# Attention layer with grouped key heads and routed low-rank experts

A Trainium2 kernel in raw Bass, and a series of changes to it. Each change is traced through the code, then its result is given.

The work is cut into 96 entries: key and value projections, queries, output projection, and two groups of eight for the experts, with attention run between the products of the query entries and of the first two output entries. Each entry is a block product made from seven smaller products; SP loads `staged`, GpSimd or VectorE forms its sums, ScalarE, or GpSimd where `pool_rounds` is true, rounds each slot into `s_hi` and VectorE keeps the remainder in `s_lo`. The other operand is held for a whole set of entries in `t_hi` and `t_lo`, filled from `t_raw` or from a tile loaded ahead. TensorE multiplies high by high, high by low and low by high into banks 0 to 3, from which ScalarE and VectorE take the results. All order between engines comes from hand-written semaphore waits, and `Plan` computes many of their counts.

## The inputs

The reference program's inputs, by name, type and shape:

~~~text
x: float32 [16, 128, 1024]
ctx_4096: float32 [16, 128, 1024]
mask_1x1xSxS2_ff0: float32 [1, 1, 128, 128]
g_xattn: float32 [1]
g_ffn: float32 [1]
L0_xattn_q_proj_w: float32 [4096, 1024]
L0_xattn_k_proj_w: float32 [1024, 1024]
L0_xattn_v_proj_w: float32 [1024, 1024]
L0_xattn_o_proj_w: float32 [1024, 4096]
L0_xattn_q_norm_w: float32 [128]
L0_xattn_k_norm_w: float32 [128]
L0_ffn_A: float32 [64, 16, 1024]
L0_ffn_B: float32 [64, 1024, 16]
L0_ffn_Wr: float32 [64, 1024]
~~~

## The kernel

This version passes the check below. Parts that the changes do not touch are left out, as marked.

~~~python
import concourse.bass as bass
from concourse import mybir
from contextlib import ExitStack
FP32 = mybir.dt.float32
FP32R = mybir.dt.float32r
ALU = mybir.AluOpType
ACT = mybir.ActivationFunctionType
AX = mybir.AxisListType
P = 128
S = 128
BATCHES = 16
HIDDEN = 1024
HALF = 512
HEADS, KV_HEADS, HEAD_DIM = 32, 8, 128
EXPERTS, RANK, TOPK = 64, 16, 16
EPS = 1e-5
LOWEST = -3.0e38
PAIRS = 8
SEVEN = (0, 1, 2, 3, 4, 5, 6)
BANK_OF = (0, 1, 2, 3, 0, 2, 3)
KV0, QA0, O0, A0, B0, ENTRIES = 0, 16, 48, 80, 88, 96
class Entry:
# ... lines 23 to 36 left out
TAUS = 10
TOKEN_SETS = (2, 3)
AHEAD_SETS, AHEAD = (5, 6, 7), (0, 1, 2, 3)
LAST_AHEAD_SET = 9
FIRST_AHEAD_SETS = (1, 2)
FILL_POSITIONS = (2, 4, 5, 6, 7, 8, 9)
FILL_POSITIONS_AHEAD = (1, 2, 3, 4, 7, 8, 9)
class Plan:
# ... lines 45 to 88 left out
    def a_order(self, e):
# ... lines 90 to 92 left out
        return SEVEN if entry.ks else ()
    def t_fill(self, t, k):
        return 7 * t + self.t_order[t].index(k) + 1
    def next(self, e):
        e += 1
        while e < ENTRIES and not self.entries[e].ks:
            e += 1
        return e if e < ENTRIES else None
# ... lines 101 to 130 left out
class Declared:
    def __init__(self, nc, arrays):
        def arg(name):
            return nc.dram_tensor(f"in_{name}", arrays[name].shape, FP32, kind="ExternalInput").ap()
        def scratch(name, *shape):
            return nc.dram_tensor(name, shape, FP32).ap()
# ... lines 137 to 148 left out
        self.y = nc.dram_tensor("out_y", (BATCHES, S, HIDDEN), FP32, kind="ExternalOutput").ap()
# ... lines 150 to 170 left out
def build(nc, d):
    with ExitStack() as ctx:
        program(nc, d, Plan(), [ctx.enter_context(nc.psum_tensor(f"bank{i}", [P, 512], FP32)) for i in range(8)],
                lambda name: ctx.enter_context(nc.semaphore(name)), ctx)
def program(nc, d, plan, bank, sem, ctx):
# ... lines 176 to 288 left out
    CONSTS = 5
    GATE_STEPS = 10
# ... lines 291 to 294 left out
    def finish_start(i):
        return plan.beat0[O0 + 25 + i]
# ... lines 297 to 304 left out
    GATED_AT = {2: (0, 1), 4: (2,), 5: (3,)}
    COLUMNS_AT = {4: (0, 1), 6: (2,), 7: (3,)}
    COPIED_AT = {5: (0, 1), 7: (2,), 8: (3,)}
    OUT_AT = {8: (0,)}
# ... lines 309 to 312 left out
    COMBOS = ((2, 0), (3, 2), (0, 0), (1, 1))
    ADDED = ((2, 2, True), (3, 3, True), (0, 3, False), (1, 0, False))
# ... lines 315 to 328 left out
    def loads_up_to(q):
        return (q - 24) // 2 + 1
    def loaded_ahead(tau, k):
        return tau in AHEAD_SETS and k in AHEAD or tau in FIRST_AHEAD_SETS and k == 0 or tau == LAST_AHEAD_SET and k == 0
    def ahead_tile(tau, k):
        return first_ahead if tau in FIRST_AHEAD_SETS else last_ahead if tau == LAST_AHEAD_SET else ahead[k]
    def t_loads(tau, k):
# ... lines 336 to 339 left out
    def summed_at_turn(e):
        return plan.first_of_set[entries[e].tau] == e and entries[e].tau in (1, 2, 5, 6, 7, 8, 9) or e == B0 + 1
    def pair_of_output(i):
        return 7 - i
    RESULT = ((1, 1), (0, 0), (0, 1), (1, 0))
    @block.sync
    def _(sp):
# ... lines 347 to 352 left out
        def refill(e, k):
            tau = entries[e].tau
            if plan.last_of_set[tau] != e or tau + 1 == TAUS:
                return
            tau += 1
            if loaded_ahead(tau, k):
                return
            sp.wait_ge(prod, plan.prod[e, k])
            if tau in (2, 3):
                if k == (1 if tau == 2 else 0):
                    sp.wait_ge(xt_out, 64 * (tau - 1))
                src = d.xt[tau - 2, k].rearrange("a p c -> p a c")
            else:
                src = weights(tau, k)
            sp.dma_start(t_raw[k][:, :, :], src).then_inc(t_in[k], 16)
        def load_first_ahead(tau):
            if tau == 1:
                sp.wait_ge(t0_combo, 4)
                src = weights(1, 0)
            else:
                sp.wait_ge(t_lo_done, plan.t_fill(1, 0))
                sp.wait_ge(xt_out, 64)
                src = d.xt[0, 0].rearrange("a p c -> p a c")
            sp.dma_start(first_ahead[:, :, :], src).then_inc(first_ahead_in, 16)
        def load_last_ahead():
            sp.wait_ge(ft_out, 128)
            sp.dma_start(last_ahead[:, :, :], weights(LAST_AHEAD_SET, 0)).then_inc(last_ahead_in, 16)
        def load_ahead(tau, k):
# ... lines 381 to 386 left out
            else:
                sp.wait_ge(t_lo_done, plan.t_fill(tau - 1, k))
            src = weights(tau, k)
            sp.dma_start(ahead[k][:, :, :], src).then_inc(ahead_in[k], 16)
        def stage(e, before):
            if before is not None:
                sp.wait_ge(s_lo_done, plan.fill[before, plan.a_order(before)[-1]])
            if e < QA0:
                src = d.ctx[e % 8]
            elif e < O0:
                src = d.w_q[(e - QA0) % 16]
            elif e < A0:
                c, i = (e - O0) // 8, pair_of(e - O0)
                pieces = 4 * (16 * (i // 4) + 4 * c + 4)
                for w in range(2):
                    sp.wait_ge(ot_out[w], 16 * (pieces // 2))
                src = d.heads[i, c].rearrange("p b h q -> p b (h q)")
            elif e < B0:
                i = e - A0
                sp.wait_ge(ft_out, 16 * (i + 1))
                src = d.x2t[pair_of_output(i)]
            else:
                i = e - B0
                sp.wait_ge(h_out, 16 * (i + 1))
                src = d.gated[pair_of_output(i)]
            sp.dma_start(staged[:, 0:7:3, :], src[:, 0:3, :]).then_inc(st_in, 16)
            sp.dma_start(staged[:, 4, :], src[:, 3, :]).then_inc(st12_in, 16)
# ... lines 414 to 418 left out
        def values_out(e, w):
            if w:
                sp.wait_ge(taken[3], plan.after[e, 3])
            else:
                sp.wait_ge(taken[2], plan.after[e, 5])
            out = d.values[(e % 8) // 4, w, 4 * (e // 8):4 * (e // 8) + 4, :, e % 4, :].rearrange("g t d -> t g d")
            sp.dma_start(out, vt[w][:, :, :]).then_inc(v_out[w], 16)
        def combo_copy(e, second):
            if combo_step(e, second) and combo_step(e, second)[1] < 4:
                which, step = combo_step(e, second)
                to, frm = COMBOS[step]
                sp.dma_start(d.combos[which, to], d.sets[which, frm]).then_inc(combo_copied[to], 16)
# ... lines 431 to 435 left out
        def columns_out(u):
            sp.wait_ge(xo_pool, 2 * u + 2)
            sp.dma_start(d.xt[u // 4, :, u % 4].rearrange("k p c -> p k c"), xo[:, :, :, :].rearrange("p k b q -> p k (b q)")).then_inc(xt_out, 16)
# ... lines 439 to 448 left out
        def group_keys(y, blk):
            if y:
                sp.wait_ge(s_done, 8 * y - 2 if blk else 8 * y)
            else:
                sp.wait_ge(t_lo_done, plan.t_fill(2, 0))
            for w in range(2):
                if y == 0 and blk:
# ... lines 456 to 476 left out
        def finish(beat):
            for f, at in finishing(beat):
                e, p = O0 + 24 + f, 7 - f
                if at == (5 if f == 6 else 1):
                    sp.wait_ge(taken[0], plan.after[e, 4])
                    sp.wait_ge(taken[2], plan.after[e, 5])
                    sp.wait_ge(taken[3], plan.after[e, 6])
                    sp.wait_ge(o_sum, parts_added(24 + f))
                    for w in range(2):
                        sp.dma_start(d.x2[tiles(p)[w]], acc[f % 2][:, 2 * w:2 * w + 2, :].rearrange("p c q -> p (c q)")).then_inc(f_out[f % 2], 16)
                if at == 9:
                    sp.wait_ge(fo_act, 4 * f + 4)
                    sp.dma_start(d.x2t[p], xo2[:, :, :]).then_inc(ft_out, 16)
        def router_weights_in():
            sp.wait_ge(t_lo_done, ahead_free())
            sp.dma_start(rw_raw[:, :, :, :], d.w_r).then_inc(rw_in, 16)
        def gated_out(beat):
            for i, t in tiles_at(beat, OUT_AT):
                sp.wait_ge(hc_copied, 4 * i + 4)
                sp.dma_start(d.gated[pair_of_output(i)], gc[:, :, :]).then_inc(h_out, 16)
        def rows2_in(i):
            b = i % 2
            if i == 0:
                sp.wait_ge(t_lo_done, plan.t_fill(LAST_AHEAD_SET, 0))
                sp.wait_ge(f_out[0], 128)
                sp.wait_ge(f_out[1], 128)
            if i == 1:
                sp.wait_ge(hc_done, 28)
            if i >= 2:
                sp.wait_ge(y_out[b], 32 * (i // 2))
            for w in range(2):
                sp.dma_start(yr[b][w][:, :], d.x2[tiles(pair_of_output(i))[w]]).then_inc(x2_in[b], 16)
        def y_rows_out(i, w):
            sp.wait_ge(y_set, 3 * i + 2 + w)
            if w == 0:
                sp.wait_ge(taken[0], plan.after[B0 + i, 4])
            sp.dma_start(d.y[tiles(pair_of_output(i))[w]], yr[i % 2][w][:, :]).then_inc(y_out[i % 2], 16)
        b_in = [d.sets[0, b].rearrange("p (k c) -> p k c", k=4) for b in range(4)]
        stage(0, None)
        sp.dma_start(t_raw[0][:, :, :], b_in[0]).then_inc(t_in[0], 16)
        sp.dma_start(t_raw[4][:, :, :], b_in[1]).then_inc(t_in[4], 16)
        sp.dma_start(t_raw[1][:, :, :], b_in[2]).then_inc(b12_in, 16)
        sp.dma_start(b11_again[:, :, :], b_in[0]).then_inc(again_in[0], 16)
        sp.dma_start(t_raw[5][:, :, :], b_in[3]).then_inc(t_in[5], 16)
        sp.dma_start(b21_again[:, :, :], b_in[1]).then_inc(again_in[1], 16)
        sp.dma_start(nw[:, :], d.norm_w).then_inc(const_in, 16)
        sp.dma_start(gates_in[:, :], d.gates).then_inc(const_in, 16)
        sp.dma_start(eps[:, :], d.eps).then_inc(const_in, 16)
        sp.dma_start(ident[:, :], d.ident).then_inc(const_in, 16)
        sp.dma_start(mask[:, :], d.mask).then_inc(const_in, 16)
        rows_in(0)
        rows_in(1)
        for e in range(KV0, QA0):
            for j in SEVEN:
                if j == 1:
                    stage(e + 1, e)
                refill(e, entries[e].ks[j])
                if j == 3:
                    values_out(e, 1)
                    if e:
                        keys_out(e - 1, 0)
                if j == 4 and 1 <= e < 15:
                    rows_in(e + 1)
                if j == 6 and e:
                    keys_out(e - 1, 1)
                if j == 5:
                    values_out(e, 0)
                if j == 2:
                    combo_copy(e, False)
                if j == 3 and e in (5, 12):
                    load_first_ahead(1 if e == 5 else 2)
                if j == 6 and e and e % 2 == 0:
                    columns_out(e // 2 - 1)
        for n in range(34):
            e = QA0 + n
            for r in range(4):
                if r == 1:
                    stage(plan.next(e), e)
                for k in ((0,), (1, 2), (3, 4), (5, 6))[r]:
                    refill(e, k)
                heads_out(4 * (n - 2) + r - 1)
                if r == 0 and n % 2 and n < 32:
                    group_keys(n // 2, 0)
                if r == 0 and n % 2 == 0 and 2 <= n < 33:
                    group_values(n // 2 - 1, 0)
                if r == 2 and n % 2 == 0 and n < 32:
                    group_keys(n // 2, 1)
                if r == 2 and n % 2 and n < 32:
                    group_values(n // 2, 1)
                if n == 0 and r == 1:
                    keys_out(15, 0)
                if n == 0 and r == 3:
                    columns_out(7)
                    keys_out(15, 1)
                if r in (1, 3):
                    combo_copy(e, r == 3)
                if 18 <= n < 26 and r == 0:
                    sums_start(n - 18)
        heads_out(127)
        for q in range(2, 32):
            e = O0 + q
            for j in SEVEN:
                if j == 3 and q < 24 and 3 <= q % 8 < 7:
                    load_ahead(5 + q // 8, q % 8 - 3)
                if j == 4 and q == 25:
                    router_weights_in()
                if j == 1:
                    stage(e + 1, e)
                refill(e, j)
                if j == (3 if q < 24 else 5) and 23 <= q < 31:
                    sums_in(q + 1)
                finish(plan.beat0[e] + j)
        for e in range(A0, B0):
            for j in SEVEN:
                gated_out(plan.beat0[e] + j)
                if j == 1:
                    stage(e + 1, e)
                refill(e, j)
                finish(plan.beat0[e] + j)
                if e == A0 + 3 and j == 4:
                    load_last_ahead()
                if e == B0 - 1 and j == 6:
                    rows2_in(0)
        for i in range(PAIRS):
            e = B0 + i
            for j in SEVEN:
                gated_out(plan.beat0[e] + j)
                if j == 1 and i < PAIRS - 1:
                    stage(e + 1, e)
                if j == 1 and i:
                    y_rows_out(i - 1, 1)
                if j == 4 and i < PAIRS - 1:
                    rows2_in(i + 1)
                if j == 6:
                    y_rows_out(i, 0)
        y_rows_out(PAIRS - 1, 1)
        for b in range(2):
            sp.wait_ge(y_out[b], 32 * 4)
    @block.tensor
    def _(pe):
        def part(e, k, at):
            entry, out = entries[e], bank[BANK_OF[k]]
            if at == 0:
                pe.wait_ge(s_lo_done, plan.fill[e, k])
                if plan.first_of_set[entry.tau] == e:
                    pe.wait_ge(t_lo_done, plan.t_fill(entry.tau, k))
                if plan.before[e, k]:
                    pe.wait_ge(taken[BANK_OF[k]], plan.before[e, k])
            w = k
            cols = slice(at * P, at * P + P)
            start = k < 4 and at == 0
            out, high, low = out[:, :], t_hi[k][:, at, :], t_lo[k][:, at, :]
            if entry.tau in TOKEN_SETS:
                out = out.rearrange("p (a c) -> p a c", a=4)
                high = t_hi[k][:, :, at * P:at * P + P]
                low = t_lo[k][:, :, at * P:at * P + P]
            nc.tensor.matmul(out, s_hi[w][:, cols], high, start=start, stop=False, skip_group_check=True)
            nc.tensor.matmul(out, s_hi[w][:, cols], low, start=False, stop=False, skip_group_check=True)
            done = nc.tensor.matmul(out, s_lo[w][:, cols], high, start=False, stop=at == 3, skip_group_check=True)
            if at == 3:
                done.then_inc(prod, 1)
        def product(e, k):
            for at in range(4):
                part(e, k, at)
        def key_columns(e, w):
            n = 2 * e + w
            pe.wait_ge(k_scaled, n + 1)
            if e:
                pe.wait_ge(kt_copied, n - 1)
            for g in range(4):
                done = nc.tensor.transpose(bank[4 + w][:, g * P:g * P + P], kn[w][:, g, :], ident[:, :])
            done.then_inc(kt_done, 1)
        def x_columns(t, half):
            u = t // 2
            if half == 0:
                pe.wait_ge(x_norm, t + 1)
                if t % 2:
                    pe.wait_ge(xo_act, 3 * u + 1)
                elif u:
                    pe.wait_ge(xo_dve, 2 * u)
            elif t % 2:
                pe.wait_ge(xo_act, 3 * u + 2)
            elif u:
                pe.wait_ge(xo_act, 3 * u)
            for i in range(4):
                at = (4 * half + i) * P
                done = nc.tensor.transpose(bank[6 + half][:, i * P:i * P + P], xr[t % 2][:, at:at + P], ident[:, :])
            done.then_inc(xt_done, 1)
        def query_rows(i):
            q, j = i // 4, i % 4
            k = (3, 5, 4, 6)[j]
            pe.wait_ge(taken[BANK_OF[k]], plan.after[QA0 + q, k])
            if i:
                pe.wait_ge(q_squared, i)
            else:
                pe.wait_ge(kt_copied, 32)
            for b in range(4):
                done = nc.tensor.transpose(bank[4][:, b * S:b * S + S], qt[j][:, b, :], ident[:, :])
            done.then_inc(qt_done, 1)
# ... lines 676 to 693 left out
        def weighted_values(w):
# ... lines 695 to 702 left out
            for i in range(2):
                a, out = 2 * (r % 2) + i, bank[7][:, i * 256:i * 256 + 256].rearrange("p (h q) -> p h q", h=2)
                heads = slice(2 * pair, 2 * pair + 2)
                nc.tensor.matmul(out, v_hi[blk][:, a, :], pt_hi[:, heads, a, :], start=True, stop=False)
                nc.tensor.matmul(out, v_hi[blk][:, a, :], pt_lo[:, heads, a, :], start=False, stop=False)
                done = nc.tensor.matmul(out, v_lo[blk][:, a, :], pt_hi[:, heads, a, :], start=False, stop=True)
            done.then_inc(pv_done, 1)
        def row_columns(i, w):
# ... lines 711 to 714 left out
            for half in range(2):
# ... lines 716 to 718 left out
                for c in range(4):
                    at = (4 * half + c) * P
                    done = nc.tensor.transpose(bank[b][:, c * P:c * P + P], rows[:, at:at + P], ident[:, :])
                done.then_inc(ft_done, 1)
        def finish(beat):
            for i, at in finishing(beat):
                if at == 5:
                    row_columns(i, 0)
                if at == 7:
                    row_columns(i, 1)
        def router(i):
            out = bank[score_banks(i)[0]][:, 0:2 * S].rearrange("p (b q) -> p b q", b=2)
            pe.wait_ge(s_lo_done, plan.fill[A0 + i, 6])
            if i == 0:
                pe.wait_ge(rw_lo_done, 1)
# ... lines 734 to 737 left out
            for half in range(2):
                for at in range(4):
                    cols = slice(at * P, at * P + P)
                    high, low = (s[:, 4 * half:4 * half + 3:2, cols] for s in (s_hi_all, s_lo_all))
                    nc.tensor.matmul(out, rw_hi[:, half, at, :], high, start=half == 0 and at == 0, stop=False)
                    nc.tensor.matmul(out, rw_hi[:, half, at, :], low, start=False, stop=False)
                    done = nc.tensor.matmul(out, rw_lo[:, half, at, :], high, start=False, stop=half == 1 and at == 3)
            done.then_inc(rt_done, 1)
        def score_rows(i):
            b = score_banks(i)[1]
            pe.wait_ge(rt_copied, i + 1)
            if i < 2:
                pe.wait_ge(fo_act, 28 + 2 * i)
            else:
                pe.wait_ge(gate_step, GATE_STEPS * (i - 1) + 1)
            for w in range(2):
                done = nc.tensor.transpose(bank[b][:, w * P:w * P + P], sct[:, w * S:w * S + S], ident[:, :])
            done.then_inc(st_done, 1)
        def rank_columns(beat):
            for i, t in tiles_at(beat, COLUMNS_AT):
                n = 4 * i + t
                pe.wait_ge(h_gated, n + 1)
                if n < 2:
                    pe.wait_ge(fo_act, 31 + n)
                else:
                    pe.wait_ge(hc_copied, n - 1)
                for c in range(4):
                    done = nc.tensor.transpose(bank[6 + t % 2][:, c * P:c * P + P], ring[4 * (i % 2) + t][:, c * P:c * P + P], ident[:, :])
                done.then_inc(hc_done, 1)
        def spare_products(n):
            pe.wait_ge(s_lo_done, plan.fill[0, 6])
            for _ in range(n):
                nc.tensor.matmul(bank[7][:, :], s_hi[6][:, 0:P], t_hi[0][:, 0, :], start=True, stop=True)
        for e in range(KV0, QA0):
            for j, k in enumerate(entries[e].ks):
                if e == 0 and k in (1, 2):
                    spare_products(10 if k == 1 else 5)
                product(e, k)
                if e and j == 0 and e == 1:
                    pe.wait_ge(const_in, 16 * CONSTS)
                if e and j == 2:
                    key_columns(e - 1, 0)
                    x_columns(e - 1, 0)
                if e and j == 3:
                    x_columns(e - 1, 1)
                if e and j == 5:
                    key_columns(e - 1, 1)
        for n in range(34):
            e = QA0 + n
            for r in range(4):
                i = 4 * (n - 1) + r
                if 0 <= i < 128:
                    query_rows(i)
                if n == 0 and r == 2:
                    key_columns(15, 0)
                    x_columns(15, 0)
                    x_columns(15, 1)
                if n == 0 and r == 3:
                    key_columns(15, 1)
                for t in range(7 * r, 7 * r + 7):
                    part(e, t // 4, t % 4)
                    if t % 7 == 2:
                        if 0 <= i < 128:
                            scores(i)
                        if 0 <= i - 2 < 128:
                            probs_columns(i - 2)
                    if t % 7 == 4 and n >= 2:
                        weighted_values(4 * (n - 2) + r)
        for e in range(O0 + 2, A0):
            for j in SEVEN:
                product(e, j)
                finish(plan.beat0[e] + j)
        for e in range(A0, B0):
            for j in SEVEN:
                product(e, j)
                finish(plan.beat0[e] + j)
                rank_columns(plan.beat0[e] + j)
                if j == 3:
                    router(e - A0)
                if j == 4:
                    score_rows(e - A0)
        for e in range(B0, ENTRIES):
            for j in SEVEN:
                product(e, j)
# ... lines 822 to 829 left out
    def before_next(e, j):
        order, count = plan.a_order(plan.next(e)) if plan.next(e) else (), len(entries[e].ks)
        first = count - 3 if plan.last_of_set[entries[e].tau] == e else count - 2
        return {first: order[:2], first + 1: order[2:4]}.get(j, ())
    def after_start(e, j):
        if e == 0:
            return ()
        return {0: (4, 5), 1: (6,)}.get(j, ())
    def pool_rounds(e):
        return QA0 < e <= O0 + 2
    SLOT_BEATS = ((0, 1), (2, 3), (4, 5), (6,))
    @block.scalar
    def _(act):
        def fill_t(beat):
            for tau, k in plan.t_due.get(beat, ()):
                if loaded_ahead(tau, k):
                    act.wait_ge(prod, plan.prod[plan.last_of_set[tau - 1], k])
                    if tau in FIRST_AHEAD_SETS:
                        act.wait_ge(first_ahead_in, 16 * tau)
                    elif tau == LAST_AHEAD_SET:
                        act.wait_ge(last_ahead_in, 16)
                    else:
                        act.wait_ge(ahead_in[k], 16 * (AHEAD_SETS.index(tau) + 1))
                    nc.scalar.copy(t_hi[k][:, :, :], ahead_tile(tau, k)[:, :, :]).then_inc(t_hi_done, 1)
                else:
                    act.wait_ge(t_in[k], 16 * t_loads(tau, k))
                    nc.scalar.copy(t_hi[k][:, :, :], t_raw[k][:, :, :]).then_inc(t_hi_done, 1)
        def fill_s(e, ks):
            if e is None or pool_rounds(e):
                return
            if ks and A0 < e <= B0:
                act.wait_ge(rt_done, e - A0)
            for k in ks:
                if plan.slot_free[e, k]:
                    act.wait_ge(prod, plan.slot_free[e, k])
                staged_ready(act, e, k)
                nc.scalar.copy(s_hi[k][:, :], staged[:, k, :]).then_inc(s_hi_done, 1)
        def first_product(e):
            act.wait_ge(prod, plan.prod[e, 0])
# ... lines 869 to 885 left out
        def key_columns(e, w):
            act.wait_ge(kt_done, 2 * e + w + 1)
            if e == 0:
                act.wait_ge(kw_set, 1)
            if e:
                act.wait_ge(kt_out[w], 16 * e)
            nc.scalar.activation(kt[w][:, :, :], bank[4 + w][:, :].rearrange("p (g t) -> p g t", g=4), ACT.Copy,
                                 scale=kw[:, :]).then_inc(kt_copied, 1)
# ... lines 894 to 912 left out
        def query_tile(n):
# ... lines 914 to 916 left out
            else:
                act.wait_ge(t_lo_done, plan.t_fill(2, 0))
            nc.scalar.copy(qt[2][:, :, :], bank[0][:, :].rearrange("p (b q) -> p b q", b=4)).then_inc(taken[0], 1)
        def sums_tile(q):
            act.wait_ge(prod, plan.prod[O0 + q, 4])
            if q < 2:
                act.wait_ge(s_done, 128 if q else 126)
            else:
                act.wait_ge(acc_out[q % 2], 16 * added_before(q))
            nc.scalar.copy(acc[q % 2][:, 0, :], bank[0][:, :]).then_inc(taken[0], 1)
# ... lines 927 to 967 left out
        def finish(beat):
            for i, at in finishing(beat):
                if at in (1, 2):
                    w = at - 1
                    n = 2 * i + w
                    act.wait_ge(f_aggr, n + 1)
                    nc.scalar.activation(x_ln[w][:, :], x_mv[w][:, 1:2], ACT.Ln, bias=eps[:, :]).then_inc(f_logged, 1)
                    act.wait_ge(f_logged, n + 1)
                    nc.scalar.activation(x_seed[w][:, :], x_ln[w][:, :], ACT.Exp, scale=-0.5).then_inc(f_seeded, 1)
                if at in (6, 8):
                    w = (at - 6) // 2
                    for half in range(2):
                        act.wait_ge(ft_done, 4 * i + 2 * w + half + 1)
                        if w == 0 and i:
                            act.wait_ge(ft_out, 16 * i)
                        elif w == 0:
                            act.wait_ge(t_lo_done, ahead_free())
                        block = {(0, 0): 0, (1, 0): 1, (1, 1): 2, (0, 1): 3}[w, half]
                        nc.scalar.copy(xo2[:, block, :], bank[4 + 2 * w + half][:, :]).then_inc(fo_act, 1)
# ... lines 987 to 994 left out
        def rank_tile(i):
            act.wait_ge(prod, plan.prod[A0 + i, 4])
            if i < 2:
                act.wait_ge(f_norm, 14 + 2 * i)
# ... lines 999 to 1014 left out
        def first_t(k):
            if k in (0, 4, 5):
                act.wait_ge(t_in[k], 16)
            else:
                act.wait_ge(t0_combo, {2: 1, 3: 2, 1: 3, 6: 4}[k])
            nc.scalar.copy(t_hi[k][:, :, :], t_raw[k][:, :, :]).then_inc(t_hi_done, 1)
        fill_s(0, (0, 4, 6))
        first_t(0)
# ... lines 1023 to 1084 left out
        for q in range(2, 32):
            e = O0 + q
            for j in SEVEN:
# ... lines 1088 to 1095 left out
                if j == 3 and q == 27:
                    router_weights()
        for e in range(A0, B0):
            for j in SEVEN:
                if j == 0:
                    first_product(e)
                if j == 4:
                    router_scores(e - A0)
                    rank_tile(e - A0)
                fill_s(e, after_start(e, j))
                finish(plan.beat0[e] + j)
                if j == 6:
                    router_exps(e - A0)
                rank_columns(plan.beat0[e] + j)
                fill_s(e + 1, before_next(e, j))
                fill_t(plan.beat0[e] + j)
        for e in range(B0, ENTRIES):
            for j in SEVEN:
                if j == 0:
                    first_product(e)
                fill_s(e, after_start(e, j))
                rank_columns(plan.beat0[e] + j)
                fill_s(plan.next(e), before_next(e, j))
                fill_t(plan.beat0[e] + j)
    @block.vector
    def _(dve):
        def low(out, whole, hi):
            return nc.vector.tensor_tensor(out, whole, hi.bitcast(FP32), ALU.subtract)
        def fill_t(beat):
            for tau, k in plan.t_due.get(beat, ()):
                dve.wait_ge(t_hi_done, plan.t_fill(tau, k))
                whole = ahead_tile(tau, k) if loaded_ahead(tau, k) else t_raw[k]
                low(t_lo[k][:, :, :], whole[:, :, :], t_hi[k][:, :, :]).then_inc(t_lo_done, 1)
        def turn_sums(e, j):
            if e + 1 == ENTRIES or j != 4 or not summed_at_turn(e + 1):
                return
            at = plan.sums[e + 1] - 4
            dve.wait_ge(st_in, 16 * (plan.order[e + 1] + 1))
            nc.vector.tensor_tensor(staged[:, 2, :], staged[:, 3, :], staged[:, 6, :], ALU.subtract).then_inc(s_sum, 1)
            dve.wait_ge(s_sum, at + 1)
            nc.vector.tensor_tensor(staged[:, 1, :], staged[:, 2, :], staged[:, 0, :], ALU.subtract).then_inc(s_sum, 1)
            nc.vector.tensor_tensor(staged[:, 3, :], staged[:, 0, :], staged[:, 3, :], ALU.subtract).then_inc(s_sum, 1)
            dve.wait_ge(st12_in, 16 * (plan.order[e + 1] + 1))
            dve.wait_ge(s_sum, at + 2)
            nc.vector.tensor_tensor(staged[:, 5, :], staged[:, 4, :], staged[:, 1, :], ALU.add).then_inc(s_sum, 1)
        def fill_s(e, ks):
            for k in ks:
                dve.wait_ge(s_hi_done, plan.fill[e, k])
                low(s_lo[k][:, :], staged[:, k, :], s_hi[k][:, :]).then_inc(s_lo_done, 1)
        def plus(out, a, k):
            return nc.vector.tensor_tensor(out, a, bank[BANK_OF[k]][:, :], ALU.add).then_inc(taken[BANK_OF[k]], 1)
        def minus(out, a, k):
            return nc.vector.tensor_tensor(out, a, bank[BANK_OF[k]][:, :], ALU.subtract).then_inc(taken[BANK_OF[k]], 1)
# ... lines 1149 to 1156 left out
        def third_product(e):
            dve.wait_ge(prod, plan.prod[e, 2])
            dve.wait_ge(taken[1], plan.after[e, 1])
            from_bank(ev[:, :], 2, usum[:, :])
# ... lines 1161 to 1170 left out
        def flat(t):
            return t[:, :, :].rearrange("p b q -> p (b q)")
# ... lines 1173 to 1191 left out
        def normalise(t):
            w = t % 2
            dve.wait_ge(x_step, 5 * (t + 1))
            nc.vector.tensor_scalar(xr[w][:, :], xr[w][:, :], x_mv[w][:, 0:1], x_rstd[w][:, :], ALU.subtract, ALU.mult).then_inc(x_norm, 1)
        def flat_xo(t, k):
            return t[:, k, :, :].rearrange("p k q -> p (k q)")
        def columns(t):
            u = t // 2
            dve.wait_ge(xt_done, 2 * t + 1)
            dve.wait_ge(xo_act, 3 * u + 1)
            nc.vector.tensor_tensor(flat_xo(xo, 2), bank[6][:, :], flat_xo(xo, 0), ALU.add).then_inc(xo_dve, 1)
            dve.wait_ge(xo_act, 3 * u + 3)
            nc.vector.tensor_tensor(flat_xo(xo, 3), flat_xo(xo, 5), bank[6][:, :], ALU.add).then_inc(xo_dve, 1)
        def values_low(n):
            blk = 1 - n % 2
            dve.wait_ge(v_hi_done, n + 1)
            low(v_lo[blk][:, :, :], v_raw[blk][:, :, :], v_hi[blk][:, :, :]).then_inc(v_lo_done, 1)
        def query_tile(n, j):
            e = QA0 + n
            if n:
                dve.wait_ge(s_done, 4 * n - 3 + j)
            else:
                dve.wait_ge(t_lo_done, plan.t_fill(2, 0))
            (result22 if j == 0 else result12 if j == 1 else result21)(e, flat(qt[j]))
        def sums_tile(q, k):
            if q >= 2:
                dve.wait_ge(acc_out[q % 2], 16 * added_before(q))
            elif k != 5 or q == 0:
                if k == 6 and q:
                    dve.wait_ge(pt_done, 127)
                else:
                    dve.wait_ge(s_done, {3: 128 if q else 125, 5: 126, 6: 127}[k])
            at = {3: 3, 5: 1, 6: 2}[k]
            {3: result22, 5: result12, 6: result21}[k](O0 + q, acc[q % 2][:, at, :])
        def softmax_max(i):
            w = i % 2
            dve.wait_ge(s_done, i + 1)
            dve.wait_ge(q_step, 5 * (i + 1))
            if i == 0:
                dve.wait_ge(kt_copied, 32)
            if i >= 3:
                dve.wait_ge(pt_done, i - 2)
            for b in range(4):
                done = nc.vector.scalar_tensor_tensor(pr[i % 3][:, b, :], bank[6][:, b * S:b * S + S], q_rstd[w][:, b:b + 1], mask[:, :],
                                                      ALU.mult, ALU.add)
            done.then_inc(s_masked, 1)
            dve.wait_ge(s_masked, i + 1)
            nc.vector.tensor_reduce(nmax[w][:, :], pr[i % 3][:, :, :], AX.X, ALU.max, negate=True).then_inc(s_max, 1)
        def softmax_norm(i):
            w = i % 2
# ... lines 1242 to 1272 left out
        def normalise2(f, w):
# ... lines 1274 to 1277 left out
            elif w == 0:
                dve.wait_ge(t_lo_done, ahead_free())
            nc.vector.tensor_scalar(xr2[w][:, :], acc[b][:, 2 * w:2 * w + 2, :].rearrange("p c q -> p (c q)"), x_mv[w][:, 0:1],
                                    x_rstd[w][:, :], ALU.subtract, ALU.mult).then_inc(f_norm, 1)
        def finish(beat):
            for i, at in finishing(beat):
                if at in (0, 1):
                    rows2(i, at)
                if at in (3, 4):
                    normalise2(i, at - 3)
# ... lines 1288 to 1340 left out
        def y_rows(i, j):
            b, e = i % 2, B0 + i
            left, right = slice(0, HALF), slice(HALF, HIDDEN)
            if j == 3:
                dve.wait_ge(x2_in[b], 32 * (i // 2 + 1))
                if i == 0:
                    dve.wait_ge(rt_done, 8)
                result22(e, ct[0][:, :])
                dve.wait_ge(taken[3], plan.after[e, 3])
                nc.vector.scalar_tensor_tensor(yr[b][1][:, right], ct[0][:, :], tg2[:, :], yr[b][1][:, right], ALU.mult, ALU.add).then_inc(y_set, 1)
            if j == 4:
                dve.wait_ge(prod, plan.prod[e, 4])
                nc.vector.scalar_tensor_tensor(yr[b][0][:, left], bank[0][:, :], tg2[:, :], yr[b][0][:, left], ALU.mult, ALU.add).then_inc(taken[0], 1)
            if j == 5:
                result12(e, ct[1][:, :])
                dve.wait_ge(taken[2], plan.after[e, 5])
                nc.vector.scalar_tensor_tensor(yr[b][0][:, right], ct[1][:, :], tg2[:, :], yr[b][0][:, right], ALU.mult, ALU.add).then_inc(y_set, 1)
            if j == 7:
                result21(e, ct[2][:, :])
                dve.wait_ge(taken[3], plan.after[e, 6])
                nc.vector.scalar_tensor_tensor(yr[b][1][:, left], ct[2][:, :], tg2[:, :], yr[b][1][:, left], ALU.mult, ALU.add).then_inc(y_set, 1)
        def first_t(k):
            if k in (1, 3):
                dve.wait_ge(t0_combo, 4 if k == 1 else 3)
            dve.wait_ge(t_hi_done, plan.t_fill(0, k))
            low(t_lo[k][:, :, :], t_raw[k][:, :, :], t_hi[k][:, :, :]).then_inc(t_lo_done, 1)
        fill_s(0, (0, 4, 6))
        first_t(0)
# ... lines 1369 to 1371 left out
        dve.wait_ge(again_in[0], 16)
        nc.vector.tensor_tensor(t_raw[2][:, :, :], t_raw[1][:, :, :], b11_again[:, :, :], ALU.add).then_inc(t0_combo, 1)
        fill_s(0, (3, 5))
        dve.wait_ge(t_in[5], 16)
        nc.vector.tensor_tensor(t_raw[3][:, :, :], t_raw[5][:, :, :], t_raw[1][:, :, :], ALU.add).then_inc(t0_combo, 1)
        first_t(2)
        dve.wait_ge(t0_combo, 2)
        nc.vector.tensor_tensor(t_raw[1][:, :, :], t_raw[3][:, :, :], b11_again[:, :, :], ALU.add).then_inc(t0_combo, 1)
        first_t(3)
        dve.wait_ge(again_in[1], 16)
        dve.wait_ge(t0_combo, 3)
        nc.vector.tensor_tensor(t_raw[6][:, :, :], b21_again[:, :, :], t_raw[1][:, :, :], ALU.add).then_inc(t0_combo, 1)
        first_t(1)
        first_t(5)
# ... lines 1386 to 1457 left out
        for q in range(2, 32):
            e = O0 + q
            for j in SEVEN:
# ... lines 1461 to 1474 left out
                finish(plan.beat0[e] + j)
                turn_sums(e, j)
                fill_s(e + 1, before_next(e, j))
                fill_t(plan.beat0[e] + j)
                if j == 3 and q == 28:
                    router_weights()
        for e in range(A0, B0):
            i = e - A0
            for j in SEVEN:
                if j == 0:
# ... lines 1485 to 1502 left out
                fill_s(e, after_start(e, j))
                finish(plan.beat0[e] + j)
                turn_sums(e, j)
                fill_s(e + 1, before_next(e, j))
                fill_t(plan.beat0[e] + j)
        for e in range(B0, ENTRIES):
            for j in SEVEN:
                if j == 0:
                    if e == B0:
                        rank_tile(7, 3)
                        choose(7, 2)
                    else:
                        y_rows(e - 1 - B0, 7)
                if j == 1:
                    second_product(e)
                    if e == B0:
                        choose(7, 3)
                if j == 2:
                    third_product(e)
                y_rows(e - B0, j)
                fill_s(e, after_start(e, j))
                turn_sums(e, j)
                fill_s(plan.next(e), before_next(e, j))
                fill_t(plan.beat0[e] + j)
        y_rows(PAIRS - 1, 7)
    @block.gpsimd
    def _(pool):
        def newton(step, after, ss, scale, seed, v, t, out):
            nc.gpsimd.tensor_scalar(v, ss, scale, EPS, ALU.mult, ALU.add).then_inc(step, 1)
            nc.gpsimd.tensor_tensor(t, seed, seed, ALU.mult).then_inc(step, 1)
            pool.wait_ge(step, after - 3)
            nc.gpsimd.tensor_tensor(t, t, v, ALU.mult).then_inc(step, 1)
            pool.wait_ge(step, after - 2)
            nc.gpsimd.tensor_scalar(t, t, -0.5, 1.5, ALU.mult, ALU.add).then_inc(step, 1)
            pool.wait_ge(step, after - 1)
            nc.gpsimd.tensor_tensor(out, t, seed, ALU.mult).then_inc(step, 1)
        def sums(e):
            if e is None or summed_at_turn(e):
                return
            at = plan.sums[e] - 4
            if e == 1:
                pool.wait_ge(t_lo_done, plan.t_fill(0, 5))
            pool.wait_ge(st_in, 16 * (plan.order[e] + 1))
            nc.gpsimd.tensor_tensor(staged[:, 2, :], staged[:, 3, :], staged[:, 6, :], ALU.subtract).then_inc(s_sum, 1)
            pool.wait_ge(s_sum, at + 1)
            nc.gpsimd.tensor_tensor(staged[:, 1, :], staged[:, 2, :], staged[:, 0, :], ALU.subtract).then_inc(s_sum, 1)
            nc.gpsimd.tensor_tensor(staged[:, 3, :], staged[:, 0, :], staged[:, 3, :], ALU.subtract).then_inc(s_sum, 1)
            pool.wait_ge(st12_in, 16 * (plan.order[e] + 1))
            pool.wait_ge(s_sum, at + 2)
            nc.gpsimd.tensor_tensor(staged[:, 5, :], staged[:, 4, :], staged[:, 1, :], ALU.add).then_inc(s_sum, 1)
        def fill_s(e, ks):
            for k in ks:
                pool.wait_ge(prod, plan.slot_free[e, k])
                staged_ready(pool, e, k)
                nc.gpsimd.tensor_copy(s_hi[k][:, :], staged[:, k, :]).then_inc(s_hi_done, 1)
        def combo_add(e, second):
            if combo_step(e, second) and combo_step(e, second)[1] >= 2:
                which, step = combo_step(e, second)
                to, frm, raw = ADDED[step - 2]
                pool.wait_ge(combo_copied[to], 16 * which)
                if not raw:
                    pool.wait_ge(combo_added[frm], 16 * which)
                part = d.sets[which, frm] if raw else d.combos[which, frm]
# ... lines 1566 to 1592 left out
        def finish(beat):
            for i, at in finishing(beat):
                if at in (2, 3):
                    w = at - 2
                    n = 2 * i + w
                    pool.wait_ge(f_seeded, n + 1)
                    newton(f_step, 5 * (n + 1), x_mv[w][:, 1:2], 1.0, x_seed[w][:, :], x_v[w][:, :], x_t[w][:, :], x_rstd[w][:, :])
# ... lines 1600 to 1700 left out
~~~

## The check

Each version is built for the chip and then run in the instruction-level simulator with its race detector on. The run must end, and the outputs must be finite and agree with the reference within bounds. A version can fail by a data race (a PSUM bank conflict among them), a semaphore race, a deadlock, NaN or inf, wrong values, a read of memory that it has not written, or a refusal by the build. The simulator fills memory that was never written with NaN and refuses most reads of bytes that still belong to an earlier tile.

## Change 1, to the kernel above

~~~diff
--- before.py
+++ after.py
@@ -543,8 +543,6 @@
                     values_out(e, 0)
                 if j == 2:
                     combo_copy(e, False)
-                if j == 3 and e in (5, 12):
-                    load_first_ahead(1 if e == 5 else 2)
                 if j == 6 and e and e % 2 == 0:
                     columns_out(e // 2 - 1)
         for n in range(34):
@@ -588,14 +586,12 @@
                 finish(plan.beat0[e] + j)
         for e in range(A0, B0):
             for j in SEVEN:
-                gated_out(plan.beat0[e] + j)
                 if j == 1:
                     stage(e + 1, e)
                 refill(e, j)
                 finish(plan.beat0[e] + j)
-                if e == A0 + 3 and j == 4:
-                    load_last_ahead()
-                if e == B0 - 1 and j == 6:
+                gated_out(plan.beat0[e] + j)
+                if e == B0 - 1 and j == 4:
                     rows2_in(0)
         for i in range(PAIRS):
             e = B0 + i
~~~

The change removes the sync-engine calls of `load_first_ahead` and `load_last_ahead`, moves `gated_out` behind `finish` in the `A0` loop, and issues `rows2_in(0)` at `j == 4` instead of 6. Two things are to be checked: whether the waits in `rows2_in(0)` can be met without work queued behind it, and whether `first_ahead_in` and `last_ahead_in` reach the counts for which ScalarE's `fill_t` waits.

`rows2_in(0)` waits for `f_out[0]` and `f_out[1]` at 128 and for `t_lo_done` at `plan.t_fill(LAST_AHEAD_SET, 0)`. `finish` adds 2 × 16 for each of eight `f`, four to each semaphore, which makes 128, and `finish_start(7)` is `plan.beat0[A0]`, seven entries before. The third count is 7 × 9 plus a position from 1 to 7, so 64 or more. It needs VectorE's `low` for set 9, which follows a ScalarE copy that waits for `last_ahead_in`. Only `load_last_ahead` adds to that semaphore and its single call is gone, so this wait can never be met.

`first_ahead_in` gets 16 from each `load_first_ahead`; both calls, at `e in (5, 12)`, are gone, so it stays 0. `loaded_ahead(1, 0)` is true, hence SP's `refill` returns without a load and ScalarE's `fill_t` waits for `16 * tau`, which is 16. ScalarE reaches this wait long before set 9. VectorE stops on `t_hi_done` behind it, TensorE lacks freed banks and `t_lo[0]`, and SP's later waits on `taken` and `s_lo_done` lack their counts. No instruction in any queue can add to `first_ahead_in`, so the kernel deadlocks.

Verdict: it deadlocks.

Result: the version deadlocked.

~~~text
DeadlockException: Deadlock detected!
simulate(): machine quiescent with 41 timeline(s) still parked — deadlock:
  core 0 I-15906: parked on SemWait { wait: SyncWait { sync_type: semaphore, id: 111, ant_name: Some("first_ahead_in"), wait_mode: sem_ge_imm, wait_value: Some(16), wait_reg: None }, receive_overhead_ns: 8 }
  core 0 I-15908: parked on DeviceAcquire { device: Engine { engine: Activation, component: WAIT_STAGE }, role: OTHER, parts: DeviceParts { mask: 65535, mode: 0 } }
  core 0 I-21172: parked on SemWait { wait: SyncWait { sync_type: semaphore, id: 120, ant_name: Some("t_hi_done"), wait_mode: sem_ge_imm, wait_value: Some(8), wait_reg: None }, receive_overhead_ns: 7 }
  core 0 I-21174: parked on DeviceAcquire { device: Engine { engine: DVE, component: WAIT_STAGE }, role: OTHER, parts: DeviceParts { mask: 65535, mode: 0 } }
[cut]
~~~

## Change 2, to the kernel above

~~~diff
--- before.py
+++ after.py
@@ -1210,8 +1210,6 @@
             e = QA0 + n
             if n:
                 dve.wait_ge(s_done, 4 * n - 3 + j)
-            else:
-                dve.wait_ge(t_lo_done, plan.t_fill(2, 0))
             (result22 if j == 0 else result12 if j == 1 else result21)(e, flat(qt[j]))
         def sums_tile(q, k):
             if q >= 2:
@@ -1521,7 +1519,6 @@
                     third_product(e)
                 y_rows(e - B0, j)
                 fill_s(e, after_start(e, j))
-                turn_sums(e, j)
                 fill_s(plan.next(e), before_next(e, j))
                 fill_t(plan.beat0[e] + j)
         y_rows(PAIRS - 1, 7)
@@ -1540,8 +1537,6 @@
             if e is None or summed_at_turn(e):
                 return
             at = plan.sums[e] - 4
-            if e == 1:
-                pool.wait_ge(t_lo_done, plan.t_fill(0, 5))
             pool.wait_ge(st_in, 16 * (plan.order[e] + 1))
             nc.gpsimd.tensor_tensor(staged[:, 2, :], staged[:, 3, :], staged[:, 6, :], ALU.subtract).then_inc(s_sum, 1)
             pool.wait_ge(s_sum, at + 1)
~~~

The change removes VectorE's `t_lo_done` wait in `query_tile` at `n == 0`, the `turn_sums` call in the `B0` loop, and GpSimd's `t_lo_done` wait in `sums` at `e == 1`. Two things are to be checked: whether the sums in `staged` and their `s_sum` increments are still made for entry `B0 + 1`, and whether VectorE's first writes of `qt` follow every access to memory they share.

`summed_at_turn(B0 + 1)` is true through `e == B0 + 1`, so GpSimd's `sums(B0 + 1)` returns at once. `turn_sums(e, j)` works for `e + 1`; the call left in the `A0` loop ends with entry `B0`. The removed call was the only writer of the sums of `B0 + 1`, so `s_sum` stops at `plan.sums[B0]`, four short.

ScalarE's `fill_s` for `B0 + 1`, due from `j == 5` of `B0`, stands at `staged_ready` for a summed slot. Only GpSimd still has increments of `s_sum`, from `sums(B0 + 2)` on, and that call first waits for `st_in`. SP issues that load in `stage(B0 + 2, B0 + 1)`, which needs every `s_lo_done` of `B0 + 1` and so ScalarE's copies. SP stops even before it, in `gated_out`, on `hc_copied`, whose copies are queued on ScalarE behind the same fill. SP, ScalarE and GpSimd close the circle.

The `qt` writes decide nothing here: the dropped wait counted VectorE's own `low` instructions, and `part(QA0, 0, 0)` still waits for `t_fill(2, 0)` before any query product exists.

Verdict: it deadlocks.

Result: the version deadlocked.

~~~text
DeadlockException: Deadlock detected!
simulate(): machine quiescent with 16 timeline(s) still parked — deadlock:
  Core 0: SP waits for ACT, ACT waits for PL, PL waits for SP.
  Core 0: SP is stuck at I-1461 (DMACopy, kernel.py:496): h
~~~

## Change 3, to the kernel above

~~~diff
--- before.py
+++ after.py
@@ -764,14 +764,8 @@
                 for c in range(4):
                     done = nc.tensor.transpose(bank[6 + t % 2][:, c * P:c * P + P], ring[4 * (i % 2) + t][:, c * P:c * P + P], ident[:, :])
                 done.then_inc(hc_done, 1)
-        def spare_products(n):
-            pe.wait_ge(s_lo_done, plan.fill[0, 6])
-            for _ in range(n):
-                nc.tensor.matmul(bank[7][:, :], s_hi[6][:, 0:P], t_hi[0][:, 0, :], start=True, stop=True)
         for e in range(KV0, QA0):
             for j, k in enumerate(entries[e].ks):
-                if e == 0 and k in (1, 2):
-                    spare_products(10 if k == 1 else 5)
                 product(e, k)
                 if e and j == 0 and e == 1:
                     pe.wait_ge(const_in, 16 * CONSTS)
@@ -1540,8 +1534,6 @@
             if e is None or summed_at_turn(e):
                 return
             at = plan.sums[e] - 4
-            if e == 1:
-                pool.wait_ge(t_lo_done, plan.t_fill(0, 5))
             pool.wait_ge(st_in, 16 * (plan.order[e] + 1))
             nc.gpsimd.tensor_tensor(staged[:, 2, :], staged[:, 3, :], staged[:, 6, :], ALU.subtract).then_inc(s_sum, 1)
             pool.wait_ge(s_sum, at + 1)
~~~

The change removes `spare_products` and its two calls from TensorE's stream, and GpSimd's `t_lo_done` wait in `sums` at `e == 1`. Two things are to be checked: whether the `st_in` wait alone orders the writes of `sums(1)` into `staged` after every read of entry 0, and whether every later use of `bank[7]` is independent of the matmuls and the `s_lo_done` wait in `spare_products`.

Entry 0's slots of `staged` are read by seven ScalarE copies and by seven VectorE `low` instructions, each of which waits for its copy through `s_hi_done`. The sums of entry 0 read slots too, but each ends before the copy of the slot that it writes. SP's `stage(1, 0)` waits for `s_lo_done` at the last fill of entry 0, a count of seven that needs all seven `low`. Only then does it load slots 0, 3 and 6 and add 16 to `st_in`. The Trainium skill, "DMA: Bandwidth & Descriptors", states that the full 16 means all data has landed, and one such load is in flight at a time. `sums(1)` waits for that count, and for `st12_in` before slot 4. The dropped `t_lo_done` wait counted reads of `t_raw`, which `sums` does not touch.

The spare matmuls wrote `bank[7]` without an increment, and `BANK_OF` names banks 0 to 3 only. The first later user is `x_columns(0, 1)`, whose transposes write the bank themselves, exactly as `x_columns(0, 0)` does in `bank[6]`, where no spare matmul ran; `weighted_values` opens with `start=True`. Each `part(0, k, 0)` keeps its own `s_lo_done` and `t_lo_done` waits, and `prod` is incremented only in `part`, so every count stands.

Verdict: it passes the check.

Result: the version passed the check.

## Change 4, on top of change 3

~~~diff
--- before.py
+++ after.py
@@ -1118,7 +1118,7 @@
         def fill_t(beat):
             for tau, k in plan.t_due.get(beat, ()):
                 dve.wait_ge(t_hi_done, plan.t_fill(tau, k))
-                whole = ahead_tile(tau, k) if loaded_ahead(tau, k) else t_raw[k]
+                whole = ahead[k] if loaded_ahead(tau, k) else t_raw[k]
                 low(t_lo[k][:, :, :], whole[:, :, :], t_hi[k][:, :, :]).then_inc(t_lo_done, 1)
         def turn_sums(e, j):
             if e + 1 == ENTRIES or j != 4 or not summed_at_turn(e + 1):
@@ -1204,8 +1204,6 @@
             e = QA0 + n
             if n:
                 dve.wait_ge(s_done, 4 * n - 3 + j)
-            else:
-                dve.wait_ge(t_lo_done, plan.t_fill(2, 0))
             (result22 if j == 0 else result12 if j == 1 else result21)(e, flat(qt[j]))
         def sums_tile(q, k):
             if q >= 2:
@@ -1515,7 +1513,6 @@
                     third_product(e)
                 y_rows(e - B0, j)
                 fill_s(e, after_start(e, j))
-                turn_sums(e, j)
                 fill_s(plan.next(e), before_next(e, j))
                 fill_t(plan.beat0[e] + j)
         y_rows(PAIRS - 1, 7)
~~~

The change makes VectorE's `fill_t` read `ahead[k]` for every set loaded ahead, and removes the `t_lo_done` wait in `query_tile` and the `turn_sums` call in the `B0` loop. Two things are to be checked: whether `low` subtracts `t_hi[k]` from the same tile that ScalarE copied into it, and whether entry `B0 + 1` still gets its sums in `staged` and its `s_sum` increments.

ScalarE copies `ahead_tile(tau, k)` into `t_hi[k]`: `first_ahead` for sets 1 and 2, `last_ahead` for set 9, `ahead[k]` for sets 5 to 7. VectorE now takes `ahead[k]` for all of them, so the tiles differ at (1, 0), (2, 0) and (9, 0). For (1, 0), SP loads `first_ahead` at `e == 5`. The first load into `ahead[0]` is `load_ahead(5, 0)`, at `q == 3`, entry 51.

The `low` for (1, 0) runs far earlier: `load_first_ahead(2)` at `e == 12` waits for `t_lo_done` at `plan.t_fill(1, 0)`, so SP cannot leave the key and value loop without it. VectorE therefore reads `ahead[0]` before anything has been put there, so its bytes were never written or belong to another tile. The check fails either read; a chip would put a wrong remainder into `t_lo[0]`.

A second fault stands in the `B0` loop. `summed_at_turn(B0 + 1)` keeps GpSimd from making those sums, and the removed `turn_sums` was their only other maker, so four `s_sum` increments are missing. That is entry 89, while the read of `ahead[0]` falls among the first sixteen entries and is met first.

Verdict: it reads memory that it has not written, or goes out of bounds.

Result: the version read memory that it had not written, or went out of bounds.

~~~text
RuntimeError: Attempt to read data for sbuf tensor ahead0_129 (id: 86) accessed memory that's potentially conflicting with
  - x_rows1_82 (line 154, 
~~~
